# Test-time-trained linear attention, layer norm and top-2 mixture-of-experts feed-forward

A Trainium2 kernel in Tile, and a series of changes to it. Each change is traced through the code, then its result is given.

The kernel walks 32 chunks of 128 tokens. For each chunk, `prep` projects keys and queries, `invert` solves the 32-wide diagonal blocks, `join` combines them in one `pn` stage and three `pz` levels, and `step` updates the fast weights; `shared`, `routed`, `collect` and `dense` do the feed-forward part. These are Python generators; `step` advances `join` itself, and of the parts handed to it `interleave` always resumes the one with the smallest yielded work divided by its weight, which fixes the order in which instructions are written. The PSUM pools `ps_p`, `ps_s` and `ps_f` have 2, 3 and 3 slots, and tile dependencies and slot releases order the engines. The shapes fix B at 2 (`L` fills 32 partitions from `HB` times `B` rows), HC at 2 (`cf` must be the router's third yield) and DC at 4 (a `wd` tile of `DC * D` columns must hold `OB1`).

## The inputs

The reference program's inputs, by name, type and shape:

~~~text
L0_attn_in_seq: float32 [2, 4096, 512]
L0_attn_theta_K: float32 [512, 512]
L0_attn_theta_V: float32 [512, 512]
L0_attn_theta_Q: float32 [512, 512]
L0_attn_W0: float32 [512, 512]
L0_attn_b0: float32 [512]
L0_ffn_routing_W: float32 [8, 512]
L0_ffn_expert_bias: float32 [8]
L0_ffn_sW1: float32 [512, 256]
L0_ffn_sb1: float32 [256]
L0_ffn_sW2: float32 [256, 512]
L0_ffn_sb2: float32 [512]
L0_ffn_rW1: float32 [8, 512, 256]
L0_ffn_rb1: float32 [8, 256]
L0_ffn_rW2: float32 [8, 256, 512]
L0_ffn_rb2: float32 [8, 512]
~~~

## The kernel

This version passes the check below.

~~~python
from contextlib import ExitStack
import concourse.bass as bass
import concourse.tile as tile
from concourse import mybir
from concourse.masks import make_identity
from concourse._compat import with_exitstack
F32 = mybir.dt.float32
BF16 = mybir.dt.bfloat16
I32 = mybir.dt.int32
AF = mybir.ActivationFunctionType
ALU = mybir.AluOpType
AX = mybir.AxisListType
P = 128
LR = 0.01
EPS = 1e-5
SB = 32
HB = SB // 2
NB = P // SB
K = 2
GROUPS = (23, 8)
NW = 3
KQ_PACE, X_PACE, C_PACE = 1.0, 0.7, 10.0
PREP, INVERT = 13.5, 95.0
SKIP = 1 << 20
PSUM = bass.MemoryType.PSUM
def interleave(parts):
    live = [[0.0, total, gen] for total, gen in parts]
    while live:
        part = min(live, key=lambda p: p[0] / p[1])
        try:
            part[0] += next(part[2])
        except StopIteration:
            live.remove(part)
def part_of(gen, amount):
    done = 0.0
    while done < amount:
        try:
            n = next(gen)
        except StopIteration:
            return
        done += n
        yield n
def tile_order(n):
    starts = [0]
    for i in range(NW - 1):
        starts.append(starts[-1] + len(range(i, n, NW)))
    return [starts[k % NW] + k // NW for k in range(n)]
def held(gen, amount):
    yield amount
    yield from gen
@with_exitstack
def postln_block(ctx: ExitStack, tc: tile.TileContext, x, xT, thK, thV, thQ, w0, b0, masks, blk,
                 unit, order, rw, eb, w1s, b1s, w2s, b2s, b2e, wcat, out):
    nc = tc.nc
    B, S, D = x.shape
    NCH = S // P
    DC = D // P
    E = rw.shape[1]
    HF = w1s.shape[1]
    HC = HF // P
    T = B * P
    O2, OB1, OB2 = DC * HF, DC * HF + HC * D, DC * HF + HC * D + HC
    WROW = OB2 + D
    assert sum(GROUPS) == NCH - 1 and wcat.shape[1] == WROW
    BETA = 2.0 * LR / D
    const = ctx.enter_context(tc.tile_pool(name="const", bufs=1))
    xtp = ctx.enter_context(tc.tile_pool(name="xtp", bufs=2))
    xp = ctx.enter_context(tc.tile_pool(name="xp", bufs=3))
    kqp = ctx.enter_context(tc.tile_pool(name="kqp", bufs=2))
    prepp = ctx.enter_context(tc.tile_pool(name="prepp", bufs=2))
    stepp = ctx.enter_context(tc.tile_pool(name="stepp", bufs=2))
    ytp = ctx.enter_context(tc.tile_pool(name="ytp", bufs=1))
    hp = ctx.enter_context(tc.tile_pool(name="hp", bufs=1))
    gp = ctx.enter_context(tc.tile_pool(name="gp", bufs=2))
    cp = ctx.enter_context(tc.tile_pool(name="cp", bufs=2))
    plp = ctx.enter_context(tc.tile_pool(name="plp", bufs=1))
    sm = ctx.enter_context(tc.tile_pool(name="sm", bufs=2))
    invp = ctx.enter_context(tc.tile_pool(name="invp", bufs=1))
    dram = ctx.enter_context(tc.tile_pool(name="dram", bufs=2, space=bass.MemoryType.DRAM))
    ps_p = ctx.enter_context(tc.tile_pool(name="ps_p", bufs=2, space=PSUM))
    ps_s = ctx.enter_context(tc.tile_pool(name="ps_s", bufs=3, space=PSUM))
    ps_f = ctx.enter_context(tc.tile_pool(name="ps_f", bufs=3, space=PSUM))
    xT_t, x_t = {}, {}
    def load_xT(c):
        xT_t[c] = xtp.tile([P, DC, B, P], F32, tag="xT", name=f"xT_{c}")
        nc.sync.dma_start(out=xT_t[c], in_=xT[c])
    def load_x(c):
        x_t[c] = xp.tile([P, B, D], F32, tag="x", name=f"x_{c}")
        nc.sync.dma_start(out=x_t[c],
                          in_=x[:, c * P:(c + 1) * P, :].rearrange("s p d -> p s d"))
    load_xT(0)
    def weight(src, name):
        t = const.tile([P, DC, D], F32, tag=name, name=name)
        nc.sync.dma_start(out=t, in_=src.rearrange("(c p) e -> p c e", p=P))
        return t
    thK_sb = weight(thK, "thK")
    thQ_sb = weight(thQ, "thQ")
    ident = const.tile([P, P], F32, tag="ident", name="ident")
    make_identity(nc, ident)
    ones = const.tile([P, P], F32, tag="ones", name="ones")
    nc.gpsimd.memset(ones, 1.0)
    mask = const.tile([P, 2, P], F32, tag="mask", name="mask")
    nc.sync.dma_start(out=mask, in_=masks)
    blk_sb = const.tile([P, NB], F32, tag="blk", name="blk")
    nc.sync.dma_start(out=blk_sb, in_=blk)
    unit_sb = const.tile([P, 2, SB], F32, tag="unit", name="unit")
    nc.sync.dma_start(out=unit_sb, in_=unit)
    load_xT(1)
    nthV_sb = weight(thV, "thV")
    nc.scalar.mul(nthV_sb, nthV_sb, -1.0)
    W = []
    brep = []
    for s in range(B):
        W.append(weight(w0, f"W{s}"))
        bt = const.tile([P, D], F32, tag=f"brep{s}", name=f"brep{s}")
        nc.sync.dma_start(out=bt, in_=b0.partition_broadcast(P))
        brep.append(bt)
    load_x(0)
    load_x(1)
    rw_sb = const.tile([P, DC, E], F32, tag="rw", name="rw")
    nc.sync.dma_start(out=rw_sb, in_=rw.rearrange("(c p) e -> p c e", p=P))
    eb_sb = const.tile([P, E], F32, tag="eb", name="eb")
    nc.sync.dma_start(out=eb_sb, in_=eb.partition_broadcast(P))
    b1_sb = const.tile([P, HC], F32, tag="b1", name="b1")
    nc.sync.dma_start(out=b1_sb, in_=b1s)
    b2_sb = const.tile([P, D], F32, tag="b2", name="b2")
    nc.sync.dma_start(out=b2_sb, in_=b2s.partition_broadcast(P))
    b1e_sb = const.tile([P, E, HC], F32, tag="b1e", name="b1e")
    nc.sync.dma_start(out=b1e_sb, in_=wcat[:, OB1:OB2].rearrange("(e p) h -> p e h", p=P))
    w1_sb = const.tile([P, DC, HF], F32, tag="w1", name="w1")
    nc.sync.dma_start(out=w1_sb, in_=w1s.rearrange("(c p) h -> p c h", p=P))
    w2_sb = const.tile([P, HC, D], F32, tag="w2", name="w2")
    nc.sync.dma_start(out=w2_sb, in_=w2s.rearrange("(c p) d -> p c d", p=P))
    wbuf = []
    for i in range(NW):
        wbuf.append(const.tile([P, WROW], F32, tag=f"wb{i}", name=f"wb{i}"))
    lower = const.tile([P, E, E], F32, tag="lower", name="lower")
    nc.vector.memset(lower, 0.0)
    for e in range(1, E):
        nc.vector.memset(lower[:, e, 0:e], 1.0)
    def counted(name, n, step, base=0, per_partition=0):
        i = plp.tile([P, n], I32, tag="iota", name=f"i_{name}")
        nc.gpsimd.iota(i, pattern=[[step, n]], base=base, channel_multiplier=per_partition)
        t = const.tile([P, n], F32, tag=name, name=name)
        nc.vector.tensor_copy(t, i)
        return t
    NGM = max(GROUPS)
    NTM = K * B * NGM + E - 1
    row_p = counted("row_p", 1, 0, 0, 1)
    time_p = const.tile([P, len(GROUPS)], F32, tag="time_p", name="time_p")
    nc.sync.dma_start(out=time_p, in_=order[:, 0:P].rearrange("g p -> p g"))
    by_128 = counted("by_128", B * NGM, P)
    code = counted("code", B * NGM, P, 0, 1)
    kk = const.tile([P, K, E], F32, tag="kk", name="kk")
    for k in range(K):
        nc.vector.memset(kk[:, k, :], float(k))
    before = const.tile([P, P], BF16, tag="before", name="before")
    nc.vector.tensor_tensor(before, mask[:, 1, :], ident, ALU.subtract)
    ones16 = const.tile([P, P], BF16, tag="ones16", name="ones16")
    nc.vector.memset(ones16, 1.0)
    class Group:
        def __init__(self, g, c0, n):
            self.g, self.c0, self.n = g, c0, n
            self.rows = n * T
            self.cap = self.rows
            self.tiles = K * self.rows // P + E - 1
            self.order = tile_order(self.tiles)
        def begin(self):
            g = self.g
            def d(tag, shape):
                return dram.tile(shape, F32, tag=f"{tag}{g}", name=f"{tag}{g}", bufs=1)
            self.y, self.base = d("gy", [self.rows, D]), d("gb", [self.rows, D])
            self.tables = [d(f"gt{i}", [E * self.cap, 1]) for i in range(B * K)]
            self.ex = d("ge", [self.tiles * P, D])
            zero = plp.tile([P, E * self.cap // P], F32, tag="big", name=f"zero{g}")
            nc.vector.memset(zero, 0.0)
            for table in self.tables:
                nc.sync.dma_start(out=table.rearrange("(p n) o -> p (n o)", p=P), in_=zero)
            def t(tag, shape, dt=F32):
                return plp.tile(shape, dt, tag=f"{tag}{g}", name=f"{tag}{g}")
            i = plp.tile([P, E], I32, tag="iota", name=f"i_first{g}")
            nc.gpsimd.iota(i, pattern=[[self.cap, E]], base=0, channel_multiplier=0)
            self.first = t("first", [P, E])
            nc.vector.tensor_copy(self.first, i)
            self.next = t("next", [P, E])
            nc.vector.tensor_copy(self.next, self.first)
            self.cw = t("cw", [P, self.n, B, K])
            self.row = t("row", [P, self.n, B, K])
            self.widx = t("widx", [P, self.tiles], I32)
            self.gidx = t("gidx", [P, self.tiles], I32)
            self.sidx = t("sidx", [P, self.n, B, K], I32)
    groups, of_step = [], {}
    for g, n in enumerate(GROUPS):
        groups.append(Group(g, sum(GROUPS[:g]), n))
        for i in range(n):
            of_step[groups[g].c0 + i] = groups[g]
    def layernorm(t, tag, c, s, scalar=False):
        st = sm.tile([P, 6], F32, tag=tag + "st", name=f"{tag}st_{c}_{s}")
        nc.vector.bn_stats(st, t[:, s, :])
        mv = sm.tile([P, 2], F32, tag=tag + "mv", name=f"{tag}mv_{c}_{s}", bufs=3)
        nc.vector.bn_aggr(mv, st)
        rstd = sm.tile([P, 1], F32, tag=tag + "rs", name=f"{tag}rs_{c}_{s}", bufs=3)
        nc.vector.tensor_scalar(rstd, mv[:, 1:2], EPS, None, ALU.add)
        nc.scalar.activation(rstd, rstd, AF.Sqrt)
        yield
        nc.vector.reciprocal(rstd, rstd)
        if scalar:
            shift = sm.tile([P, 1], F32, tag=tag + "sh", name=f"{tag}sh_{c}_{s}")
            nc.vector.tensor_scalar(shift, mv[:, 0:1], rstd, -1.0, ALU.mult, ALU.mult)
            nc.scalar.activation(t[:, s, :], t[:, s, :], AF.Identity, bias=shift, scale=rstd)
        else:
            nc.vector.tensor_scalar(t[:, s, :], t[:, s, :], mv[:, 0:1], rstd,
                                    ALU.subtract, ALU.mult)
        yield
    prepared = {}
    def prep(c):
        xt = xT_t[c]
        KQ = kqp.tile([P, DC, B, 2, P], F32, tag="kq", name=f"kq_{c}")
        for j, th in enumerate((thK_sb, thQ_sb)):
            for ec in range(0, DC, 2):
                ps = ps_p.tile([P, 2, B, P], F32, tag="pp", name=f"pkq_{c}_{j}_{ec}")
                for i in range(2):
                    for dc in range(DC):
                        nc.tensor.matmul(
                            ps[:, i].rearrange("p s t -> p (s t)"),
                            th[:, dc, (ec + i) * P:(ec + i + 1) * P],
                            xt[:, dc].rearrange("p s t -> p (s t)"),
                            start=(dc == 0), stop=(dc == DC - 1))
                    yield KQ_PACE
                for i in range(2):
                    nc.scalar.copy(KQ[:, ec + i, :, j, :], ps[:, i])
        A1 = prepp.tile([P, B, P], F32, tag="A1", name=f"A1_{c}", bufs=1)
        AQ = prepp.tile([P, B, P], F32, tag="AQ", name=f"AQ_{c}")
        for s in range(B):
            ps = ps_p.tile([P, 2, P], F32, tag="pp", name=f"pa_{c}_{s}")
            for ec in range(DC):
                nc.tensor.matmul(ps.rearrange("p j t -> p (j t)"), KQ[:, ec, s, 0, :],
                                 KQ[:, ec, s].rearrange("p j t -> p (j t)"),
                                 start=(ec == 0), stop=(ec == DC - 1))
            nc.vector.tensor_scalar(A1[:, s, :], ps[:, 0, :], 1.0, -BETA, ALU.add, ALU.mult)
            nc.vector.scalar_tensor_tensor(AQ[:, s, :], ps[:, 1, :], 1.0, mask[:, 1, :],
                                           ALU.add, ALU.mult)
            yield KQ_PACE
        dL = dram.tile([NB, B, SB, SB], F32, tag="dL", name=f"dL_{c}")
        for q in range(NB):
            r = slice(q * SB, (q + 1) * SB)
            nc.sync.dma_start(out=dL[q].rearrange("s i j -> i s j"), in_=A1[r, :, r])
        M = A1
        nc.gpsimd.tensor_tensor(M, A1, mask[:, 0:1, :].broadcast_to([P, B, P]), ALU.mult)
        L = invp.tile([P, SB, SB], F32, tag="L", name=f"L_{c}")
        for q in range(NB):
            nc.sync.dma_start(
                out=L[q * SB:(q + 1) * SB].rearrange("p i j -> p (i j)"),
                in_=dL[q].rearrange("s i j -> s (i j)")[None].broadcast_to([HB, B, SB * SB]))
        X = invp.tile([P, 2, SB], F32, tag="X", name=f"X_{c}")
        nc.gpsimd.tensor_copy(X, unit_sb)
        prepared[c] = KQ, AQ, M, L, X
    def invert(c):
        M, L, X = prepared[c][2:]
        for j in range(SB - 1):
            for h in range(2):
                if j >= h * HB:
                    nc.vector.scalar_tensor_tensor(X[:, h, j + 1:], L[:, j + 1:, j],
                                                   X[:, h, j:j + 1], X[:, h, j + 1:],
                                                   ALU.mult, ALU.add)
            if j % 2 == 1 or j >= HB:
                yield X_PACE
        dX = dram.tile([NB, 2, HB * B, SB], F32, tag="dX", name=f"dX_{c}")
        for q in range(NB):
            nc.sync.dma_start(out=dX[q].rearrange("h p i -> p h i"), in_=X[q * SB:(q + 1) * SB])
        CT = invp.tile([P, B, SB], F32, tag="CT", name=f"CT_{c}")
        nc.sync.dma_start(out=CT, in_=dX.rearrange("q h (k s) i -> (q h k) s i", s=B))
        yield C_PACE
        C = invp.tile([P, B, SB], F32, tag="C", name=f"C_{c}")
        nc.vector.transpose(C.rearrange("p s j -> p (s j)"), CT.rearrange("p s j -> p (s j)"))
        DD = []
        for n, t in (("D", C), ("DT", CT)):
            d = prepp.tile([P, B, NB, SB], F32, tag=n, name=f"{n}_{c}", bufs=1)
            nc.vector.tensor_tensor(d, t[:, :, None, :].broadcast_to([P, B, NB, SB]),
                                    blk_sb[:, None, :, None].broadcast_to([P, B, NB, SB]),
                                    ALU.mult)
            DD.append(d.rearrange("p s q j -> p s (q j)"))
        prepared[c] = *prepared[c][:2], M, DD[0], DD[1]
        yield 1.0
    def join(c):
        M, D_, DT = prepared.pop(c)[2:]
        ps = ps_p.tile([P, B, P], F32, tag="pp", name=f"pn_{c}")
        for s in range(B):
            nc.tensor.matmul(ps[:, s, :], M[:, s, :], D_[:, s, :], start=True, stop=True)
        N = prepp.tile([P, B, P], F32, tag="N", name=f"N_{c}", bufs=1)
        nc.scalar.copy(N, ps)
        yield None
        Z = DT
        for l in range(1, NB):
            ps = ps_p.tile([P, B, P], F32, tag="pp", name=f"pz_{c}_{l}")
            for s in range(B):
                nc.tensor.matmul(ps[:, s, :], N[:, s, :], Z[:, s, :], start=True, stop=True)
            Z = prepp.tile([P, B, P], F32, tag="Z", name=f"Z_{c}_{l}", bufs=2)
            nc.vector.tensor_tensor(Z, ps, DT, ALU.add)
            yield Z
    normed = {}
    def step(c):
        KQ, AQ = prepared[c][:2]
        xt, xc = xT_t.pop(c), x_t.pop(c)
        y = xc
        R, F, K, O, norm = [], [], [], [], []
        levels = join(c)
        for s in range(B):
            ps = ps_s.tile([P, D], F32, tag="ps", name=f"pr_{c}_{s}")
            for dc in range(DC):
                nc.tensor.matmul(ps, xt[:, dc, s, :], nthV_sb[:, dc, :],
                                 start=(dc == 0), stop=False)
                if dc % 2 == 1:
                    yield 2.0
            for ec in range(DC):
                nc.tensor.matmul(ps, KQ[:, ec, s, 0, :], W[s][:, ec, :],
                                 start=False, stop=(ec == DC - 1))
                if ec == 1:
                    yield 2.0
            r = stepp.tile([P, D], F32, tag="R", name=f"R_{c}_{s}")
            nc.vector.tensor_tensor(r, ps, brep[s], ALU.add)
            R.append(r)
            nc.gpsimd.tensor_tensor(xc[:, s, :], xc[:, s, :], brep[s], ALU.add)
            if s == B - 1:
                next(levels)
            yield 2.5
        for s in range(B):
            ps = ps_s.tile([P, D], F32, tag="ps", name=f"po_{c}_{s}")
            for ec in range(DC):
                nc.tensor.matmul(ps, KQ[:, ec, s, 1, :], W[s][:, ec, :],
                                 start=(ec == 0), stop=False)
                if ec == 1:
                    if s == 0:
                        next(levels)
                    yield 2.0
            O.append(ps)
            if s == 0:
                next(levels)
            yield 2.0
            if s == 0:
                for r in range(B):
                    ps = ps_s.tile([P, DC, P], F32, tag="ps", name=f"pk_{c}_{r}")
                    for ec in range(DC):
                        nc.tensor.transpose(ps[:, ec, :], KQ[:, ec, r, 0, :], ident)
                    k = stepp.tile([P, DC, P], F32, tag="K", name=f"K_{c}_{r}")
                    nc.scalar.copy(k, ps)
                    K.append(k)
                    if r == 0:
                        Y = next(levels)
                    yield 1.5
        for s in range(B):
            ps = ps_s.tile([P, D], F32, tag="ps", name=f"pe_{c}_{s}")
            nc.tensor.matmul(ps, Y[:, s, :], R[s], start=True, stop=True)
            f = stepp.tile([P, D], F32, tag="F", name=f"F_{c}_{s}")
            nc.scalar.mul(f, ps, -BETA)
            F.append(f)
            yield 3.0
        for s in range(B):
            nc.tensor.matmul(O[s], AQ[:, s, :], F[s], start=False, stop=True)
            nc.vector.tensor_tensor(y[:, s, :], O[s], xc[:, s, :], ALU.add)
            yield 2.0
            for ec in range(DC):
                ps = ps_s.tile([P, D], F32, tag="ps", name=f"pw_{c}_{s}_{ec}")
                nc.tensor.matmul(ps, K[s][:, ec, :], F[s], start=True, stop=True)
                nc.vector.tensor_tensor(W[s][:, ec, :], ps, W[s][:, ec, :], ALU.add)
                yield 1.0
            ps = ps_s.tile([P, D], F32, tag="ps", name=f"pb_{c}_{s}")
            nc.tensor.matmul(ps, ones, F[s], start=True, stop=True)
            nc.vector.tensor_tensor(brep[s], ps, brep[s], ALU.add)
            yield 1.0
            norm.append(layernorm(y, "a", c, s))
            next(norm[s])
            if s == B - 1:
                next(norm[0])
            yield 0.1
        normed[c] = y, norm[B - 1]
    def router(c, yT):
        def small(tag, shape=(P, B, E), bufs=1):
            return sm.tile(list(shape), F32, tag=tag, name=f"{tag}_{c}", bufs=bufs)
        ps = ps_f.tile([P, B, E], F32, tag="pf", name=f"pl_{c}")
        for s in range(B):
            for dc in range(DC):
                nc.tensor.matmul(ps[:, s, :], yT[:, dc, s, :], rw_sb[:, dc, :],
                                 start=(dc == 0), stop=(dc == DC - 1))
        lg = small("lg")
        nc.vector.tensor_tensor(lg, ps, eb_sb[:, None, :].broadcast_to([P, B, E]), ALU.add)
        u = small("u")
        nc.vector.scalar_tensor_tensor(u, lg, -1.0, lg, ALU.mult, ALU.min)
        nc.scalar.activation(u, u, AF.Exp)
        yield
        w = small("w")
        nc.vector.tensor_scalar(w, u, 1.0, None, ALU.add)
        lnw = small("lnw")
        nc.scalar.activation(lnw, w, AF.Ln)
        rank = small("rank")
        full = [P, B, E, E]
        other = lg[:, :, None, :].broadcast_to(full)
        own = lg[:, :, :, None].broadcast_to(full)
        gt = small("gt", full)
        nc.vector.tensor_tensor(gt, other, own, ALU.is_gt)
        eq = small("eq", full)
        nc.vector.tensor_tensor(eq, other, own, ALU.is_equal)
        nc.vector.tensor_tensor(eq, eq, lower[:, None].broadcast_to(full), ALU.mult)
        nc.vector.tensor_tensor(gt, gt, eq, ALU.add)
        nc.vector.tensor_reduce(rank, gt, AX.X, ALU.add)
        yield
        wm = small("wm")
        nc.vector.tensor_scalar(wm, w, -1.0, None, ALU.add)
        z = small("z")
        nc.vector.tensor_scalar(z, wm, 0.0, None, ALU.is_equal)
        nc.vector.tensor_tensor(lnw, lnw, z, ALU.add)
        nc.vector.tensor_tensor(wm, wm, z, ALU.add)
        nc.vector.reciprocal(wm, wm)
        nc.vector.tensor_tensor(lnw, lnw, wm, ALU.mult)
        nc.vector.tensor_tensor(lnw, lnw, u, ALU.mult)
        act = small("act")
        nc.vector.scalar_tensor_tensor(act, lg, 0.0, lnw, ALU.max, ALU.add)
        nc.scalar.activation(act, act, AF.Sqrt)
        if c not in of_step:
            nc.vector.scalar_tensor_tensor(act, rank, K - 0.5, act, ALU.is_lt, ALU.mult)
            yield act
            return
        gr = of_step[c]
        j = c - gr.c0
        chosen = sm.tile([P, B, E], BF16, tag="chosen", name=f"chosen_{c}")
        nc.vector.tensor_scalar(chosen, rank, K - 0.5, None, ALU.is_lt)
        sel = small("sel", (P, B, K, E))
        full = [P, B, K, E]
        nc.vector.tensor_tensor(sel, rank[:, :, None, :].broadcast_to(full),
                                kk[:, None, :, :].broadcast_to(full), ALU.is_equal)
        yield
        ps = ps_f.tile([P, 2, B, E], F32, tag="pf", name=f"pq_{c}")
        for s in range(B):
            nc.tensor.matmul(ps[:, 0, s], before, chosen[:, s], start=True, stop=(s == 0))
            for r in range(s):
                nc.tensor.matmul(ps[:, 0, s], ones16, chosen[:, r], start=False,
                                 stop=(r == s - 1))
        for s in range(B):
            nc.tensor.matmul(ps[:, 1, 0], ones16, chosen[:, s], start=(s == 0),
                             stop=(s == B - 1))
        yield
        place = small("place")
        nc.vector.tensor_tensor(place, ps[:, 0],
                                gr.next[:, None, :].broadcast_to([P, B, E]), ALU.add)
        nc.vector.tensor_tensor(gr.next, ps[:, 1, 0], gr.next, ALU.add)
        for what, to in ((place, gr.row), (act, gr.cw)):
            v = small("selv", (P, B, K, E))
            nc.vector.tensor_tensor(v, sel, what[:, :, None, :].broadcast_to(full), ALU.mult)
            nc.vector.tensor_reduce(to[:, j], v, AX.X, ALU.add)
        ri = sm.tile([P, B, K], I32, tag="ri", name=f"ri_{c}")
        nc.vector.tensor_copy(ri, gr.row[:, j])
        for s in range(B):
            for k in range(K):
                nc.gpsimd.indirect_dma_start(
                    out=gr.tables[s * K + k],
                    out_offset=bass.IndirectOffsetOnAxis(ap=ri[:, s, k:k + 1], axis=0),
                    in_=code[:, j * B + s:j * B + s + 1], in_offset=None,
                    bounds_check=E * gr.cap - 1, oob_is_err=False)
    def shared(c):
        gr = of_step.get(c)
        if gr and c == gr.c0:
            gr.begin()
        y, norm = normed.pop(c)
        next(norm)
        yield 1.5
        yT = ytp.tile([P, DC, B, P], F32, tag="yT", name=f"yT_{c}")
        for dc in range(0, DC, 2):
            ps = ps_f.tile([P, 2, B, P], F32, tag="pf", name=f"pt_{c}_{dc}")
            for s in range(B):
                for i in range(2):
                    nc.tensor.transpose(ps[:, i, s, :], y[:, s, (dc + i) * P:(dc + i + 1) * P],
                                        ident)
            nc.scalar.copy(yT[:, dc:dc + 2].rearrange("p i s t -> p (i s t)"),
                           ps.rearrange("p i s t -> p (i s t)"))
        if gr:
            rows = slice((c - gr.c0) * T, (c - gr.c0 + 1) * T)
            nc.sync.dma_start(out=gr.y[rows].rearrange("(s p) d -> p s d", p=P), in_=y)
        yield 1.0
        routing = router(c, yT)
        next(routing)
        yield 1.5
        for s in range(B):
            nc.gpsimd.tensor_tensor(y[:, s, :], y[:, s, :], b2_sb, ALU.add)
        ps = ps_f.tile([P, HC, T], F32, tag="pf", name=f"ph_{c}")
        h = hp.tile([P, HC, B, P], F32, tag="h", name=f"h_{c}")
        for hc in range(HC):
            cf = next(routing)
            for dc in range(DC):
                nc.tensor.matmul(ps[:, hc, :], w1_sb[:, dc, hc * P:(hc + 1) * P],
                                 yT[:, dc].rearrange("p s t -> p (s t)"),
                                 start=(dc == 0), stop=(dc == DC - 1))
            nc.scalar.activation(h[:, hc].rearrange("p s t -> p (s t)"), ps[:, hc, :],
                                 AF.Silu, bias=b1_sb[:, hc:hc + 1])
            yield 2.0
        next(routing, None)
        yield 0.5
        if not gr:
            ps = ps_f.tile([E, B, P], F32, tag="pf", name=f"pct_{c}")
            for s in range(B):
                nc.tensor.transpose(ps[:, s, :], cf[:, s, :], ident)
            cfT = stepp.tile([E, B, P], F32, tag="K", name=f"cfT_{c}")
            nc.scalar.copy(cfT, ps)
            b2e_sb = stepp.tile([E, D], F32, tag="K", name="b2e")
            nc.sync.dma_start(out=b2e_sb, in_=b2e)
            yield 1.0
        for s in range(B):
            ps = ps_f.tile([P, D], F32, tag="pf", name=f"py_{c}_{s}")
            for hc in range(HC):
                nc.tensor.matmul(ps, h[:, hc, s, :], w2_sb[:, hc, :], start=(hc == 0),
                                 stop=(hc == HC - 1 and gr is not None))
            if not gr:
                nc.tensor.matmul(ps, cfT[:, s, :], b2e_sb, start=False, stop=True)
            nc.vector.tensor_tensor(y[:, s, :], ps, y[:, s, :], ALU.add)
            yield 2.0
        next(routing, None)
        if not gr:
            last.extend((y, yT, cf))
            return
        nc.sync.dma_start(out=gr.base[rows].rearrange("(s p) d -> p s d", p=P), in_=y)
        if c == gr.c0 + gr.n - 1:
            yield from plan(gr)
    last, dense_w = [], []
    def dense_weights(n):
        for _ in range(n):
            e = len(dense_w)
            if e < 2 + 1 + B:
                t = (thK_sb, thQ_sb, nthV_sb, *W)[e].rearrange("p c d -> p (c d)")
            elif e == E - 1:
                t = wbuf[0][:, 0:OB1]
            else:
                t = kqp.tile([P, DC * D], F32, tag="kq", name=f"wd_{e}")
            nc.sync.dma_start(out=t, in_=wcat[e * P:(e + 1) * P, 0:OB1])
            dense_w.append(t)
    def dense(c):
        y, yT, cf = last
        h_e = {}
        for e in range(E + 1):
            if e < E:
                w = dense_w[e]
                h_e[e] = stepp.tile([P, HC, T], F32, tag="F", name=f"hd_{e}")
                for hc in range(HC):
                    ps = ps_f.tile([P, T], F32, tag="pf", name=f"pd_{e}_{hc}")
                    for dc in range(DC):
                        nc.tensor.matmul(ps, w[:, dc * HF + hc * P:dc * HF + (hc + 1) * P],
                                         yT[:, dc].rearrange("p s t -> p (s t)"),
                                         start=(dc == 0), stop=(dc == DC - 1))
                    nc.scalar.activation(h_e[e][:, hc, :], ps, AF.Silu,
                                         bias=b1e_sb[:, e, hc:hc + 1])
                    yield 2.0
            if e > 0:
                w, h = dense_w[e - 1], h_e.pop(e - 1)
                for s in range(B):
                    ps = ps_s.tile([P, D], F32, tag="ps", name=f"pyd_{e}_{s}")
                    for hc in range(HC):
                        nc.tensor.matmul(ps, h[:, hc, s * P:(s + 1) * P],
                                         w[:, O2 + hc * D:O2 + (hc + 1) * D],
                                         start=(hc == 0), stop=(hc == HC - 1))
                    nc.vector.scalar_tensor_tensor(y[:, s, :], ps, cf[:, s, e - 1:e], y[:, s, :],
                                                   ALU.mult, ALU.add)
                    if e == E:
                        for _ in layernorm(y, "d", c, s, scalar=True):
                            pass
                        nc.sync.dma_start(out=out[s, c * P:(c + 1) * P, :], in_=y[:, s, :])
                    yield 2.0
    def plan(gr):
        NT, CAP, g = gr.tiles, gr.cap, gr.g
        def tmp(tag, shape, name=None, dt=F32):
            return plp.tile(shape, dt, tag=tag, name=f"{name or tag}_{g}")
        by_time = tmp("has", [P, NT], "by_time")
        nc.sync.dma_start(out=by_time, in_=order[g, 0:NT].partition_broadcast(P))
        count = tmp("count", [P, E])
        nc.vector.tensor_tensor(count, gr.next, gr.first, ALU.subtract)
        full = [P, E, CAP // P]
        more = tmp("big", full, "more")
        nc.vector.tensor_tensor(more, by_128[:, None, 0:CAP // P].broadcast_to(full),
                                count[:, :, None].broadcast_to(full), ALU.is_lt)
        tiles = tmp("tiles", [P, E])
        nc.vector.tensor_reduce(tiles, more, AX.X, ALU.add)
        low = tmp("low", [P, E, E])
        nc.vector.tensor_tensor(low, lower, tiles[:, None, :].broadcast_to([P, E, E]), ALU.mult)
        upto = tmp("upto", [P, E])
        nc.vector.tensor_reduce(upto, low, AX.X, ALU.add)
        nc.vector.tensor_tensor(upto, upto, tiles, ALU.add)
        past = tmp("past", [P, E])
        nc.vector.tensor_scalar(past, upto, time_p[:, g:g + 1], None, ALU.is_le)
        r = tmp("r", [P, 2])
        nc.vector.tensor_reduce(r[:, 0:1], past, AX.X, ALU.add)
        nc.vector.tensor_tensor(past, past, tiles, ALU.mult)
        nc.vector.tensor_reduce(r[:, 1:2], past, AX.X, ALU.add)
        nc.vector.scalar_tensor_tensor(r[:, 0:1], r[:, 0:1], float(CAP // P), time_p[:, g:g + 1],
                                       ALU.mult, ALU.add)
        nc.vector.tensor_tensor(r[:, 0:1], r[:, 0:1], r[:, 1:2], ALU.subtract)
        nc.vector.tensor_scalar(r[:, 0:1], r[:, 0:1], float(E * CAP // P - 1), None, ALU.min)
        r32 = tmp("r32", [P, 1], dt=I32)
        nc.vector.tensor_copy(r32, r[:, 0:1])
        yield 0.2
        wr = tmp("wr", [P, NT])
        half = (NT + 1) // 2
        for i in range(0, NT, half):
            r = slice(i, min(i + half, NT))
            full = [P, r.stop - r.start, E]
            over = tmp("big", full, f"over{i}")
            nc.vector.tensor_tensor(over, by_time[:, r, None].broadcast_to(full),
                                    upto[:, None, :].broadcast_to(full), ALU.is_ge)
            nc.vector.tensor_reduce(wr[:, r], over, AX.X, ALU.add)
        nc.vector.tensor_scalar(wr, wr, float(E - 1), float(P), ALU.min, ALU.mult)
        nc.vector.tensor_scalar(wr, wr, row_p, None, ALU.add)
        has = tmp("has", [P, NT - NW])
        nc.vector.tensor_tensor(has, wr[:, NW:], wr[:, :NT - NW], ALU.is_equal)
        nc.vector.tensor_copy(gr.widx[:, 0:NW], wr[:, 0:NW])
        nc.vector.scalar_tensor_tensor(gr.widx[:, NW:], has, float(SKIP), wr[:, NW:],
                                       ALU.mult, ALU.add)
        step = tmp("step", [P, E - 1])
        nc.vector.tensor_scalar(step, tiles[:, 0:E - 1], float(P), float(-CAP),
                                ALU.mult, ALU.add)
        n = gr.n * B * K
        full = [P, n, E - 1]
        rows = gr.row.rearrange("p n s k -> p (n s k)")
        adj = tmp("big", full, "adj")
        nc.vector.tensor_tensor(adj, rows[:, :, None].broadcast_to(full),
                                gr.first[:, None, 1:].broadcast_to(full), ALU.is_ge)
        nc.vector.tensor_tensor(adj, adj, step[:, None, :].broadcast_to(full), ALU.mult)
        sl = tmp("sl", [P, n])
        nc.vector.tensor_reduce(sl, adj, AX.X, ALU.add)
        nc.vector.tensor_tensor(gr.sidx.rearrange("p n s k -> p (n s k)"), sl, rows, ALU.add)
        codes = tmp("big", [NT, B * K, P], "codes")
        for i, table in enumerate(gr.tables):
            nc.gpsimd.indirect_dma_start(
                out=codes[:, i, :], out_offset=None, in_=table.rearrange("(r n) o -> r (n o)", n=P),
                in_offset=bass.IndirectOffsetOnAxis(ap=r32[0:NT, 0:1], axis=0),
                bounds_check=E * CAP // P - 1, oob_is_err=False)
        yield 8.0
        ps = ps_f.tile([P, NT], F32, tag="pf", name=f"pc_{g}")
        for i in range(B * K):
            nc.tensor.matmul(ps, codes[:, i, :], ident[0:NT, 0:NT], start=(i == 0),
                             stop=(i == B * K - 1))
        nc.vector.tensor_copy(gr.gidx, ps)
        yield 0.2
    def routed(gr):
        NT = gr.tiles
        g_t, gT, h_t = {}, {}, {}
        def tokens(k):
            g_t[k] = gp.tile([P, D], F32, tag="g", name=f"g_{gr.g}_{k}", bufs=3)
            nc.gpsimd.indirect_dma_start(
                out=g_t[k], out_offset=None, in_=gr.y,
                in_offset=bass.IndirectOffsetOnAxis(ap=gr.gidx[:, k:k + 1], axis=0),
                bounds_check=gr.rows - 1, oob_is_err=False)
        def weights(k):
            nc.gpsimd.indirect_dma_start(
                out=wbuf[k % NW], out_offset=None, in_=wcat,
                in_offset=bass.IndirectOffsetOnAxis(ap=gr.widx[:, k:k + 1], axis=0),
                bounds_check=E * P - 1, oob_is_err=False)
        def turn(k):
            ps = ps_f.tile([P, DC, P], F32, tag="pf", name=f"pg_{gr.g}_{k}")
            t = g_t.pop(k)
            for dc in range(DC):
                nc.tensor.transpose(ps[:, dc, :], t[:, dc * P:(dc + 1) * P], ident)
            gT[k] = gp.tile([P, DC, P], F32, tag="gT", name=f"gT_{gr.g}_{k}", bufs=1)
            nc.scalar.copy(gT[k], ps)
        def hidden(k):
            w, t = wbuf[k % NW], gT.pop(k)
            ps = ps_f.tile([P, HC, P], F32, tag="pf", name=f"phe_{gr.g}_{k}")
            for hc in range(HC):
                for dc in range(DC):
                    nc.tensor.matmul(ps[:, hc, :], w[:, dc * HF + hc * P:dc * HF + (hc + 1) * P],
                                     t[:, dc, :], start=(dc == 0), stop=(dc == DC - 1))
            h_t[k] = gp.tile([P, HC, P], F32, tag="he", name=f"he_{gr.g}_{k}")
            for hc in range(HC):
                nc.scalar.activation(h_t[k][:, hc, :], ps[:, hc, :], AF.Silu,
                                     bias=w[:, OB1 + hc:OB1 + hc + 1])
        def second(k):
            w, h = wbuf[k % NW], h_t.pop(k)
            ps = ps_f.tile([P, D], F32, tag="pf", name=f"pye_{gr.g}_{k}")
            for hc in range(HC):
                nc.tensor.matmul(ps, h[:, hc, :], w[:, O2 + hc * D:O2 + (hc + 1) * D],
                                 start=(hc == 0), stop=(hc == HC - 1))
            o = gp.tile([P, D], F32, tag="o", name=f"o_{gr.g}_{k}")
            nc.vector.tensor_tensor(o, ps, w[:, OB2:OB2 + D], ALU.add)
            v = gr.order[k]
            nc.sync.dma_start(out=gr.ex[v * P:(v + 1) * P], in_=o)
        for k in range(NW):
            tokens(k)
            weights(k)
        yield 4.5
        turn(0)
        yield 0.5
        for k in range(NT):
            if k + NW < NT:
                tokens(k + NW)
            hidden(k)
            if k + 1 < NT:
                turn(k + 1)
            yield 2.5
            second(k)
            if k + NW < NT:
                weights(k + NW)
            yield 2.0
    def collect(gr):
        got = {}
        def fetch(j):
            c = gr.c0 + j
            acc = cp.tile([P, B, D], F32, tag="acc", name=f"acc_{c}", bufs=3)
            nc.gpsimd.dma_start(out=acc,
                                in_=gr.base[j * T:(j + 1) * T].rearrange("(s p) d -> p s d", p=P))
            z = []
            for s in range(B):
                for k in range(K):
                    t = cp.tile([P, D], F32, tag=f"z{s}{k}", name=f"z_{c}_{s}_{k}")
                    nc.gpsimd.indirect_dma_start(
                        out=t, out_offset=None, in_=gr.ex,
                        in_offset=bass.IndirectOffsetOnAxis(ap=gr.sidx[:, j, s, k:k + 1], axis=0),
                        bounds_check=gr.tiles * P - 1, oob_is_err=False)
                    z.append(t)
            got[j] = acc, z
        fetch(0)
        yield 2.0
        for j in range(gr.n):
            c = gr.c0 + j
            if j + 1 < gr.n:
                fetch(j + 1)
            acc, z = got.pop(j)
            norm = []
            for s in range(B):
                for k in range(K):
                    nc.vector.scalar_tensor_tensor(acc[:, s, :], z[s * K + k],
                                                   gr.cw[:, j, s, k:k + 1], acc[:, s, :],
                                                   ALU.mult, ALU.add)
                    yield 0.8
                norm.append(layernorm(acc, "f", c, s, scalar=True))
                next(norm[s])
                yield 0.4
                if s > 0:
                    next(norm[s - 1])
            next(norm[B - 1])
            nc.scalar.dma_start(out=out[:, c * P:(c + 1) * P, :].rearrange("s p d -> p s d"),
                                in_=acc)
    TILE, COLLECT, SHARED, PLAN, DENSE = 4.5, 4.0, 15.0, 10.0, 64.0
    a, b = groups
    tiles = [routed(gr) for gr in groups]
    collects = [collect(gr) for gr in groups]
    spread = range(b.c0 + 1, NCH - 4)
    COLLECTED = {NCH - 4: 5, NCH - 3: 5, NCH - 2: 5, NCH - 1: 3}
    ahead = prep(1)
    ctx.enter_context(tc.manual_schedule(engines={mybir.EngineType.PE, mybir.EngineType.DVE}))
    interleave([(PREP, prep(0))])
    interleave([(INVERT, invert(0)), (7 * KQ_PACE, part_of(ahead, 7 * KQ_PACE))])
    for c in range(NCH):
        parts = [(49.0, step(c))]
        if c + 1 < NCH:
            parts.append((PREP - 7 * KQ_PACE + 4.0, held(ahead, 4.0)) if c == 0 else (PREP, prep(c + 1)))
        if c > 0:
            parts.append((INVERT, invert(c)))
        if c > 0:
            amount = SHARED + (PLAN if c in (b.c0, NCH - 1) else 0.0)
            parts.append((amount * (2 if c == NCH - 1 else 1), shared(c - 1)))
        if c in spread:
            amount = (a.tiles + 3) * TILE / len(spread)
            parts.append((amount, part_of(tiles[0], amount)))
        if c > spread[-1]:
            amount = COLLECTED[c] * COLLECT
            parts.append((1.5 * amount, held(part_of(collects[0], amount), 0.25 * amount)))
        interleave(parts)
        if c + 2 < NCH:
            load_xT(c + 2)
            load_x(c + 2)
        if c == NCH - 2:
            dense_weights(2)
    dense_weights(1 + B + 2)
    next(tiles[1])
    interleave([(b.tiles * TILE, tiles[1]), (60.0, shared(NCH - 1)),
                ((a.n - sum(COLLECTED.values())) * COLLECT, collects[0])])
    dense_weights(E - len(dense_w))
    interleave([(DENSE, dense(NCH - 1)), (b.n * COLLECT, collects[1])])
def _masks(np):
    i, j = np.arange(P)[:, None], np.arange(P)[None, :]
    mask = np.stack([i // SB < j // SB, i <= j], 1)
    blk = i // SB == np.arange(NB)[None, :]
    k = np.arange(P)[:, None, None] % SB // 2
    unit = np.arange(SB)[None, None, :] == np.array([0, HB])[None, :, None] + k
    return mask.astype(np.float32), blk.astype(np.float32), unit.astype(np.float32)
def kernel(**inputs):
    import numpy as np
    import concourse.bacc as bacc
    from concourse.bass_utils import run_bass_kernel_spmd
    a = {k.removeprefix("L0_"): np.asarray(v) for k, v in inputs.items()}
    x = a["attn_in_seq"]
    B, S, D = x.shape
    H = a["ffn_sW1"].shape[1]
    E = a["ffn_rW1"].shape[0]
    def rows(w):
        return w.reshape(E, w.shape[1] // P, P, w.shape[2]).transpose(0, 2, 1, 3).reshape(E, P, -1)
    wcat = np.concatenate(
        [rows(a["ffn_rW1"]), rows(a["ffn_rW2"]),
         a["ffn_rb1"].reshape(E, H // P, P).transpose(0, 2, 1),
         np.broadcast_to(a["ffn_rb2"][:, None, :], (E, P, D))], 2).reshape(E * P, -1)
    mask, blk, unit = _masks(np)
    tiles = [K * n * B + E - 1 for n in GROUPS]
    order = np.array([tile_order(n) + [0] * (max(max(tiles), P) - n) for n in tiles], np.float32)
    arrays = {
        "x": x,
        "xT": x.reshape(B, S // P, P, D // P, P).transpose(1, 4, 3, 0, 2),
        "thK": a["attn_theta_K"].T,
        "thV": a["attn_theta_V"].T,
        "thQ": a["attn_theta_Q"].T,
        "w0": a["attn_W0"].T,
        "b0": a["attn_b0"],
        "masks": mask,
        "blk": blk,
        "unit": unit,
        "order": order,
        "rw": a["ffn_routing_W"].T,
        "eb": a["ffn_expert_bias"],
        "w1": a["ffn_sW1"],
        "b1": a["ffn_sb1"].reshape(H // P, P).T,
        "w2": a["ffn_sW2"],
        "b2": a["ffn_sb2"],
        "b2e": a["ffn_rb2"],
        "wcat": wcat,
    }
    arrays = {f"{k}_in": np.ascontiguousarray(v) for k, v in arrays.items()}
    nc = bacc.Bacc("TRN2", target_bir_lowering=False, num_devices=1)
    args = [nc.dram_tensor(k, v.shape, mybir.dt.from_np(v.dtype), kind="ExternalInput").ap()
            for k, v in arrays.items()]
    out = nc.dram_tensor("y_out", x.shape, F32, kind="ExternalOutput").ap()
    with tile.TileContext(nc) as tc:
        postln_block(tc, *args, out)
    r = run_bass_kernel_spmd(nc, [arrays], core_ids=[0])
    return r.results[0]["y_out"]
~~~

## The check

Each version is built for the chip and then run in the instruction-level simulator with its race detector on. The run must end, and the outputs must be finite and agree with the reference within bounds. A version can fail by a data race (a PSUM bank conflict among them), a semaphore race, a deadlock, NaN or inf, wrong values, a read of memory that it has not written, or a refusal by the build. The simulator fills memory that was never written with NaN and refuses most reads of bytes that still belong to an earlier tile. Tile gives a tile its slot at its first write; tiles of one tag take their slots in the order in which the code first writes them, while other ready work may be reordered; a deadlock over slots is found when the kernel is built.

## Change 1, to the kernel above

~~~diff
--- before.py
+++ after.py
@@ -316,13 +316,13 @@
                 nc.tensor.matmul(ps, KQ[:, ec, s, 0, :], W[s][:, ec, :],
                                  start=False, stop=(ec == DC - 1))
                 if ec == 1:
+                    if s > 0:
+                        next(levels)
                     yield 2.0
             r = stepp.tile([P, D], F32, tag="R", name=f"R_{c}_{s}")
             nc.vector.tensor_tensor(r, ps, brep[s], ALU.add)
             R.append(r)
             nc.gpsimd.tensor_tensor(xc[:, s, :], xc[:, s, :], brep[s], ALU.add)
-            if s == B - 1:
-                next(levels)
             yield 2.5
         for s in range(B):
             ps = ps_s.tile([P, D], F32, tag="ps", name=f"po_{c}_{s}")
@@ -334,31 +334,26 @@
                         next(levels)
                     yield 2.0
             O.append(ps)
-            if s == 0:
-                next(levels)
+            Y = next(levels)
             yield 2.0
-            if s == 0:
-                for r in range(B):
-                    ps = ps_s.tile([P, DC, P], F32, tag="ps", name=f"pk_{c}_{r}")
-                    for ec in range(DC):
-                        nc.tensor.transpose(ps[:, ec, :], KQ[:, ec, r, 0, :], ident)
-                    k = stepp.tile([P, DC, P], F32, tag="K", name=f"K_{c}_{r}")
-                    nc.scalar.copy(k, ps)
-                    K.append(k)
-                    if r == 0:
-                        Y = next(levels)
-                    yield 1.5
+            ps = ps_s.tile([P, DC, P], F32, tag="ps", name=f"pk_{c}_{s}")
+            for ec in range(DC):
+                nc.tensor.transpose(ps[:, ec, :], KQ[:, ec, s, 0, :], ident)
+            k = stepp.tile([P, DC, P], F32, tag="K", name=f"K_{c}_{s}")
+            nc.scalar.copy(k, ps)
+            K.append(k)
+            yield 1.5
         for s in range(B):
             ps = ps_s.tile([P, D], F32, tag="ps", name=f"pe_{c}_{s}")
             nc.tensor.matmul(ps, Y[:, s, :], R[s], start=True, stop=True)
             f = stepp.tile([P, D], F32, tag="F", name=f"F_{c}_{s}")
             nc.scalar.mul(f, ps, -BETA)
             F.append(f)
-            yield 3.0
+            yield 1.5
         for s in range(B):
             nc.tensor.matmul(O[s], AQ[:, s, :], F[s], start=False, stop=True)
             nc.vector.tensor_tensor(y[:, s, :], O[s], xc[:, s, :], ALU.add)
-            yield 2.0
+            yield 1.0
             for ec in range(DC):
                 ps = ps_s.tile([P, D], F32, tag="ps", name=f"pw_{c}_{s}_{ec}")
                 nc.tensor.matmul(ps, K[s][:, ec, :], F[s], start=True, stop=True)
@@ -511,8 +506,9 @@
             if not gr:
                 nc.tensor.matmul(ps, cfT[:, s, :], b2e_sb, start=False, stop=True)
             nc.vector.tensor_tensor(y[:, s, :], ps, y[:, s, :], ALU.add)
+            if s == B - 1:
+                next(routing, None)
             yield 2.0
-        next(routing, None)
         if not gr:
             last.extend((y, yT, cf))
             return
@@ -745,9 +741,9 @@
     interleave([(PREP, prep(0))])
     interleave([(INVERT, invert(0)), (7 * KQ_PACE, part_of(ahead, 7 * KQ_PACE))])
     for c in range(NCH):
-        parts = [(49.0, step(c))]
+        parts = [(44.0, step(c))]
         if c + 1 < NCH:
-            parts.append((PREP - 7 * KQ_PACE + 4.0, held(ahead, 4.0)) if c == 0 else (PREP, prep(c + 1)))
+            parts.append((PREP - 7 * KQ_PACE, ahead) if c == 0 else (PREP, prep(c + 1)))
         if c > 0:
             parts.append((INVERT, invert(c)))
         if c > 0:
~~~

This change moves the `next(levels)` calls, transposes each `K` after its own `po` pass, advances `routing` before the last yield of the `py` loop, shortens `step`, and removes `held` at chunk 0. Two things are to be checked: whether `join(0)` issues its `pn` matmuls before `prep(1)`'s `pa` tiles occupy both `ps_p` slots awaiting `A1`, and whether `invert(c)` has replaced `prepared[c]` before `join(c)` pops it.

Seven yields of `ahead` are spent before the loop, so its weight at chunk 0 is 6.5. It writes the s=0 `pa` tile when resumed from 1/6.5 = 0.154 and the s=1 tile from 2/6.5 = 0.308. `step(0)` makes its first `next(levels)` when resumed from 2+2+2+2.5+2+2 = 12.5, or 12.5/44 = 0.284. The order on tag `pp` is `pa` s=0, `pn`, `pa` s=1. The first `pa` waits for `A1`'s only slot; `pn` takes the other `ps_p` slot, and its matmuls are the last reads of `M`, the old `A1` tile. That slot then frees and `pa` drains.

`invert(0)` finishes before the loop. For `c > 0`, `invert` yields 0.7 for 8 odd j below 16 and for j 16 to 30, 23 times, 16.1 in all; `C_PACE` makes 26.1. It stores `prepared[c]` when resumed from 26.1/95 = 0.275, below 0.284, so `join(c)` pops `D` and `DT`.

The four calls, in `pr` s=1, in `po` s=0 and after each `O.append`, end on the third `Z`.

Verdict: it passes the check.

Result: the version passed the check.

## Change 2, on top of change 1

~~~diff
--- before.py
+++ after.py
@@ -19,8 +19,8 @@
 K = 2
 GROUPS = (23, 8)
 NW = 3
-KQ_PACE, X_PACE, C_PACE = 1.0, 0.7, 10.0
-PREP, INVERT = 13.5, 95.0
+KQ_PACE, X_PACE, C_PACE = 1.0, 0.5, 5.0
+PREP, INVERT = 12.0, 95.0
 SKIP = 1 << 20
 PSUM = bass.MemoryType.PSUM
 def interleave(parts):
@@ -342,7 +342,7 @@
             k = stepp.tile([P, DC, P], F32, tag="K", name=f"K_{c}_{s}")
             nc.scalar.copy(k, ps)
             K.append(k)
-            yield 1.5
+        yield 2.0
         for s in range(B):
             ps = ps_s.tile([P, D], F32, tag="ps", name=f"pe_{c}_{s}")
             nc.tensor.matmul(ps, Y[:, s, :], R[s], start=True, stop=True)
~~~

This change lowers `X_PACE`, `C_PACE` and `PREP`, and replaces the yield after each `K` copy with one yield after the loop. Two things are to be checked: whether `invert(c)` still stores `D` and `DT` in `prepared[c]` before `join(c)` pops it, and whether `join(0)` reads `A1`'s old tile before `prep(1)`'s waiting `pa` tiles take both `ps_p` slots.

`invert` yields `X_PACE` 23 times: 8 odd j below 16 and 15 from 16 to 30. At 0.5 that is 11.5, and `C_PACE` brings it to 16.5. The store into `prepared[c]` runs when `invert` is resumed from 16.5/95 = 0.174. `step(c)` makes its first `next(levels)` when resumed from 12.5/44 = 0.284. `interleave` takes the smaller ratio first, so `join(c)` pops `D` and `DT`; `invert(0)` completes before the loop.

At chunk 0 `ahead` has weight 12 − 7 = 5. It writes its s=0 `pa` tile from 1/5 = 0.2 and its s=1 tile from 2/5 = 0.4. `pn` falls between them at 0.284, and the first `pz`, from 17/44 = 0.386, does too. The waiting `pa` holds one `ps_p` slot; `pn` takes the other and reads `M`, the old `A1` tile, for the last time. `A1` frees, `pa` drains, and `nc.scalar.copy(N, ps)` empties `pn`.

The moved yield lies after `step`'s 25 units. The fourth `next(levels)` still precedes the `pe` matmuls, so `Y` is the third `Z`.

Verdict: it passes the check.

Result: the version passed the check.

## Change 3, on top of change 1

~~~diff
--- before.py
+++ after.py
@@ -317,7 +317,7 @@
                                  start=False, stop=(ec == DC - 1))
                 if ec == 1:
                     if s > 0:
-                        next(levels)
+                        Y = next(levels)
                     yield 2.0
             r = stepp.tile([P, D], F32, tag="R", name=f"R_{c}_{s}")
             nc.vector.tensor_tensor(r, ps, brep[s], ALU.add)
@@ -741,7 +741,7 @@
     interleave([(PREP, prep(0))])
     interleave([(INVERT, invert(0)), (7 * KQ_PACE, part_of(ahead, 7 * KQ_PACE))])
     for c in range(NCH):
-        parts = [(44.0, step(c))]
+        parts = [(43.0, step(c))]
         if c + 1 < NCH:
             parts.append((PREP - 7 * KQ_PACE, ahead) if c == 0 else (PREP, prep(c + 1)))
         if c > 0:
~~~

This change assigns the first `next(levels)` result to `Y` and lowers the weight of `step` from 44.0 to 43.0 in `interleave`. Two things are to be checked: whether `join(0)`'s `pn` matmuls precede the second `pa` tile of `prep(1)` while `A1` has one slot, and whether `Y` holds the final `Z` level when the `pe` matmuls read it.

At chunk 0 `ahead` weighs 13.5 − 7 = 6.5 and writes its s=0 `pa` tile when resumed from 1/6.5 = 0.154, its s=1 tile from 2/6.5 = 0.308. `step(0)` reaches the first `next(levels)` from 12.5/43 = 0.291, the smaller ratio, so `pn` is written second of the three on tag `pp`. One `ps_p` slot belongs to the `pa` that waits to write `A1`; `pn` gets the other. Its matmuls are the last readers of `M`, which is the old `A1` tile, so the single `A1` slot passes on and `pa` is read out.

`join` yields `None` after `N`, then `Z` for l = 1, 2 and 3. The new assignment puts `None` in `Y`. `po` s=0 discards l = 1, and the line after `O.append` assigns l = 2 for s=0 and l = 3 for s=1. The `pe` loop follows both, so it reads the final level.

The lower weight also moves `join(c)` against `invert(c)` for `c > 0`: `prepared[c]` is stored from (23 × 0.7 + 10)/95 = 0.275, still ahead of 0.291.

Verdict: it passes the check.

Result: the version passed the check.

## Change 4, to the kernel above

~~~diff
--- before.py
+++ after.py
@@ -316,13 +316,13 @@
                 nc.tensor.matmul(ps, KQ[:, ec, s, 0, :], W[s][:, ec, :],
                                  start=False, stop=(ec == DC - 1))
                 if ec == 1:
+                    if s > 0:
+                        next(levels)
                     yield 2.0
             r = stepp.tile([P, D], F32, tag="R", name=f"R_{c}_{s}")
             nc.vector.tensor_tensor(r, ps, brep[s], ALU.add)
             R.append(r)
             nc.gpsimd.tensor_tensor(xc[:, s, :], xc[:, s, :], brep[s], ALU.add)
-            if s == B - 1:
-                next(levels)
             yield 2.5
         for s in range(B):
             ps = ps_s.tile([P, D], F32, tag="ps", name=f"po_{c}_{s}")
@@ -334,8 +334,7 @@
                         next(levels)
                     yield 2.0
             O.append(ps)
-            if s == 0:
-                next(levels)
+            Y = next(levels)
             yield 2.0
             if s == 0:
                 for r in range(B):
@@ -345,8 +344,6 @@
                     k = stepp.tile([P, DC, P], F32, tag="K", name=f"K_{c}_{r}")
                     nc.scalar.copy(k, ps)
                     K.append(k)
-                    if r == 0:
-                        Y = next(levels)
                     yield 1.5
         for s in range(B):
             ps = ps_s.tile([P, D], F32, tag="ps", name=f"pe_{c}_{s}")
@@ -354,7 +351,7 @@
             f = stepp.tile([P, D], F32, tag="F", name=f"F_{c}_{s}")
             nc.scalar.mul(f, ps, -BETA)
             F.append(f)
-            yield 3.0
+            yield 1.5
         for s in range(B):
             nc.tensor.matmul(O[s], AQ[:, s, :], F[s], start=False, stop=True)
             nc.vector.tensor_tensor(y[:, s, :], O[s], xc[:, s, :], ALU.add)
@@ -511,8 +508,9 @@
             if not gr:
                 nc.tensor.matmul(ps, cfT[:, s, :], b2e_sb, start=False, stop=True)
             nc.vector.tensor_tensor(y[:, s, :], ps, y[:, s, :], ALU.add)
+            if s == B - 1:
+                next(routing, None)
             yield 2.0
-        next(routing, None)
         if not gr:
             last.extend((y, yT, cf))
             return
@@ -745,7 +743,7 @@
     interleave([(PREP, prep(0))])
     interleave([(INVERT, invert(0)), (7 * KQ_PACE, part_of(ahead, 7 * KQ_PACE))])
     for c in range(NCH):
-        parts = [(49.0, step(c))]
+        parts = [(46.0, step(c))]
         if c + 1 < NCH:
             parts.append((PREP - 7 * KQ_PACE + 4.0, held(ahead, 4.0)) if c == 0 else (PREP, prep(c + 1)))
         if c > 0:
~~~

This change moves the first `next(levels)` ahead of a yield in the second `pr` pass, takes `Y` after each `po` pass, advances `routing` earlier, and weights `step` at 46.0. Two things are to be checked: whether the `next(levels)` calls bring `Y` to the last `Z` before `pe`, and whether `invert(c)` has put `D` and `DT` into `prepared[c]` before `join(c)` unpacks it.

`join` yields four times: `None` after `N`, then `Z` for l = 1, 2 and 3. `step` now calls it in `pr` s=1 at ec 1, in `po` s=0 at ec 1, and after each of the two `O.append` lines. That is four calls, and the last leaves l = 3 in `Y` ahead of the `pe` loop. The count is right.

The first call has moved one yield forward. `step` reaches it when resumed from 2+2+2+2.5+2+2 = 12.5, a ratio of 12.5/46 = 0.2717. `invert(c)` yields 0.7 for 23 values of j, 16.1, then 10.0 for `C_PACE`; the code that stores `DD[0]` and `DD[1]` runs only when it is resumed from 26.1/95 = 0.2747. `interleave` picks the smaller ratio, so at chunk 1 `join(1)` pops first.

The entry is still `prep`'s `KQ, AQ, M, L, X`. `D_` becomes `L`, whose `D_[:, s, :]` has 32 columns against 128 in `ps[:, s, :]`, and the build refuses the `pn` matmul. Chunk 0 escapes only because `invert(0)` finishes before the loop.

Verdict: the build refuses it.

Result: the version was refused by the build.

~~~text
AssertionError: matmul output free dimension mismatch: expected 32 (rhs free dimension), but got 128
  line 760, in postln_block: interleave(parts)
  line 31, in interleave: part[0] += next(part[2])
  line 320, in step: next(levels)
  line 289, in join: nc.tensor.matmul(ps[:, s, :], M[:, s, :], D_[:, s, :], start=True, stop=True)
~~~

## Change 5, to the kernel above

~~~diff
--- before.py
+++ after.py
@@ -321,8 +321,6 @@
             nc.vector.tensor_tensor(r, ps, brep[s], ALU.add)
             R.append(r)
             nc.gpsimd.tensor_tensor(xc[:, s, :], xc[:, s, :], brep[s], ALU.add)
-            if s == B - 1:
-                next(levels)
             yield 2.5
         for s in range(B):
             ps = ps_s.tile([P, D], F32, tag="ps", name=f"po_{c}_{s}")
@@ -334,8 +332,7 @@
                         next(levels)
                     yield 2.0
             O.append(ps)
-            if s == 0:
-                next(levels)
+            Y = next(levels)
             yield 2.0
             if s == 0:
                 for r in range(B):
@@ -345,8 +342,6 @@
                     k = stepp.tile([P, DC, P], F32, tag="K", name=f"K_{c}_{r}")
                     nc.scalar.copy(k, ps)
                     K.append(k)
-                    if r == 0:
-                        Y = next(levels)
                     yield 1.5
         for s in range(B):
             ps = ps_s.tile([P, D], F32, tag="ps", name=f"pe_{c}_{s}")
@@ -354,7 +349,7 @@
             f = stepp.tile([P, D], F32, tag="F", name=f"F_{c}_{s}")
             nc.scalar.mul(f, ps, -BETA)
             F.append(f)
-            yield 3.0
+            yield 1.5
         for s in range(B):
             nc.tensor.matmul(O[s], AQ[:, s, :], F[s], start=False, stop=True)
             nc.vector.tensor_tensor(y[:, s, :], O[s], xc[:, s, :], ALU.add)
@@ -511,8 +506,9 @@
             if not gr:
                 nc.tensor.matmul(ps, cfT[:, s, :], b2e_sb, start=False, stop=True)
             nc.vector.tensor_tensor(y[:, s, :], ps, y[:, s, :], ALU.add)
+            if s == B - 1:
+                next(routing, None)
             yield 2.0
-        next(routing, None)
         if not gr:
             last.extend((y, yT, cf))
             return
@@ -745,9 +741,9 @@
     interleave([(PREP, prep(0))])
     interleave([(INVERT, invert(0)), (7 * KQ_PACE, part_of(ahead, 7 * KQ_PACE))])
     for c in range(NCH):
-        parts = [(49.0, step(c))]
+        parts = [(46.0, step(c))]
         if c + 1 < NCH:
-            parts.append((PREP - 7 * KQ_PACE + 4.0, held(ahead, 4.0)) if c == 0 else (PREP, prep(c + 1)))
+            parts.append((PREP - 7 * KQ_PACE, ahead) if c == 0 else (PREP, prep(c + 1)))
         if c > 0:
             parts.append((INVERT, invert(c)))
         if c > 0:
~~~

This change removes the `next(levels)` from the `pr` loop, takes `Y` after each `po` pass, advances `routing` earlier, weights `step` at 46.0, and removes `held` at chunk 0. Two things are to be checked: whether `Y` is the `Z` of the last `join` level, and whether `join(0)` can get a `ps_p` slot for `pn` while `prep(1)`'s `pa` tiles wait on `A1`.

`join` yields `None`, then `Z` for l = 1, 2 and 3. `step` now calls it in `po` s=0 at ec 1 and after each of the two `O.append` lines: three calls. `Y` is therefore the l = 2 tile and the last level is never issued, a fault in the values. Values appear only when the kernel runs, and a slot deadlock is found at the build, so the next point is met first.

At chunk 0 `ahead` weighs 6.5 with no `held`. It writes its two `pa` tiles when resumed from 1/6.5 = 0.154 and 2/6.5 = 0.308. `step(0)` writes `pn` only when resumed from 17/46 = 0.370. The order on tag `pp` is `pa`, `pa`, `pn`.

Both `ps_p` slots now belong to `prep(1)`'s `pa` tiles. Each is released only after `nc.vector.tensor_scalar(A1[:, s, :], ...)` reads it, and that write needs `A1`'s single slot. The slot is held by chunk 0's `A1`, alive as `M` until the `pn` matmuls read it. `pn` waits for a `ps_p` slot, and the circle is closed.

Verdict: it deadlocks.

Result: the version deadlocked.

~~~text
DeadlockException: Deadlock detected!
Tile i_first1_9098 (needed by I-9099, InstIota from kernel.py::182) is waiting for a slot of tag 'iota' of pool 'plp' (bufs=1); all of that tag's slots are held by i_first0_546.
Tile x_3_912 (needed by I-913, InstDMACopy from kernel.py::89) is waiting for a slot of tag 'x' of pool 'xp' (bufs=3); all of that tag's slots are held by x_0_137, x_1_139, x_2_520.
Tile xT_3_910 (needed by I-911, InstDMACopy from kernel.py::86) is waiting for a slot of tag 'xT' of pool 'xtp' (bufs=2); all of that tag's slots are held by xT_1_124, xT_2_518.
Tile X_2_865 (needed by I-866, InstTensorCopy from kernel.py::256) is waiting for a slot of tag 'X' of pool 'invp' (bufs=1); all of that tag's slots are held by X_1_441.
[cut]
~~~

## Change 6, to the kernel above

~~~diff
--- before.py
+++ after.py
@@ -354,7 +354,7 @@
             f = stepp.tile([P, D], F32, tag="F", name=f"F_{c}_{s}")
             nc.scalar.mul(f, ps, -BETA)
             F.append(f)
-            yield 3.0
+            yield 1.5
         for s in range(B):
             nc.tensor.matmul(O[s], AQ[:, s, :], F[s], start=False, stop=True)
             nc.vector.tensor_tensor(y[:, s, :], O[s], xc[:, s, :], ALU.add)
@@ -511,8 +511,9 @@
             if not gr:
                 nc.tensor.matmul(ps, cfT[:, s, :], b2e_sb, start=False, stop=True)
             nc.vector.tensor_tensor(y[:, s, :], ps, y[:, s, :], ALU.add)
+            if s == B - 1:
+                next(routing, None)
             yield 2.0
-        next(routing, None)
         if not gr:
             last.extend((y, yT, cf))
             return
@@ -745,9 +746,9 @@
     interleave([(PREP, prep(0))])
     interleave([(INVERT, invert(0)), (7 * KQ_PACE, part_of(ahead, 7 * KQ_PACE))])
     for c in range(NCH):
-        parts = [(49.0, step(c))]
+        parts = [(46.0, step(c))]
         if c + 1 < NCH:
-            parts.append((PREP - 7 * KQ_PACE + 4.0, held(ahead, 4.0)) if c == 0 else (PREP, prep(c + 1)))
+            parts.append((PREP - 7 * KQ_PACE, ahead) if c == 0 else (PREP, prep(c + 1)))
         if c > 0:
             parts.append((INVERT, invert(c)))
         if c > 0:
~~~

This change shortens a yield in `step`, weights `step` at 46.0, advances `routing` before the last yield of the `py` loop in `shared`, and starts the remainder of `prep(1)` at chunk 0 without `held`. Two things are to be checked: whether `router` finishes its `gr.tables` writes before `plan` reads them, and whether `join(0)`'s `pn` matmuls can take a `ps_p` slot and release `A1` for `prep(1)`.

The router runs in five advances: one after `routing` is made, two in the `hc` loop, one after that loop, and the moved one, now before the yield of the s=1 `py` pass. The fifth writes `gr.tables`. `plan(gr)` is entered only after the `py` loop ends, so its `codes` gathers are written after every scatter of the group, and the tile dependencies order them. This place holds.

At chunk 0 `ahead`, seven yields in, weighs 13.5 − 7 = 6.5 and starts at once. It writes `pa` s=0 when resumed from 1/6.5 = 0.154 and `pa` s=1 from 2/6.5 = 0.308. `step(0)` makes its first `next(levels)` at the end of the second `pr` pass, resumed from 14.5/46 = 0.315. Both `pa` tiles precede `pn` on tag `pp`.

They hold both `ps_p` slots until `tensor_scalar` moves them into the new `A1`. `A1` has one slot, held by chunk 0's tile, which is `M` and must still be read by `pn`. `pn` waits for one of the two `ps_p` slots, so nothing can proceed.

Verdict: it deadlocks.

Result: the version deadlocked.

~~~text
DeadlockException: Deadlock detected!
Tile i_first1_9218 (needed by I-9219, InstIota from kernel.py::182) is waiting for a slot of tag 'iota' of pool 'plp' (bufs=1); all of that tag's slots are held by i_first0_551.
Tile x_3_922 (needed by I-923, InstDMACopy from kernel.py::89) is waiting for a slot of tag 'x' of pool 'xp' (bufs=3); all of that tag's slots are held by x_0_137, x_1_139, x_2_525.
Tile xT_3_920 (needed by I-921, InstDMACopy from kernel.py::86) is waiting for a slot of tag 'xT' of pool 'xtp' (bufs=2); all of that tag's slots are held by xT_1_124, xT_2_523.
Tile X_2_875 (needed by I-876, InstTensorCopy from kernel.py::256) is waiting for a slot of tag 'X' of pool 'invp' (bufs=1); all of that tag's slots are held by X_1_451.
[cut]
~~~
